# A change to a kernel

A Trainium2 kernel in Tile. Each change is traced through the code before it is run; then its result is given, and at the end why.

## The inputs

From the reference program:

~~~python
kernel_name = 'mk_adj_preln_d2_adj_512_d5d6c1'
def setup_inputs(seed: int = 0):
    np.random.seed(seed)
    _w = jnp.asarray
    def _rec_inputs():
        import jax
        import jax.numpy as jnp
        _gk = jax.random.key(seed)
        x = -0.0002928 + 1 * jax.random.normal(jax.random.fold_in(_gk, 1), (64, 256, 512), jnp.float32)
        _w = (1.0 + jnp.arange(256, dtype=jnp.float32)) ** -0.5
        _w = _w / _w.mean()
        _pij = jnp.clip(0.0625 * _w[:, None] * _w[None, :], 0.0, 1.0)
        _a = jax.random.uniform(jax.random.fold_in(_gk, 2), (256, 256)) < _pij
        _af = _a.astype(jnp.float32)
        adj = _af
        return x, adj
    x, adj = _rec_inputs()
    def _L0_gnn_setup():
        import jax, jax.numpy as jnp
        import numpy as np
        B, N, D, H = (4, 2048, 512, 8)
        HD = D // H
        key = jax.random.key(seed)
        ks = jax.random.split(key, 10)
        x = jax.random.normal(ks[0], (B, N, D), dtype=jnp.float32)
        adj = (jax.random.uniform(ks[1], (N, N)) < 0.1).astype(jnp.float32)
        s = 1.0 / np.sqrt(D)
        Wq = jax.random.normal(ks[2], (D, D), dtype=jnp.float32) * s
        Wk = jax.random.normal(ks[3], (D, D), dtype=jnp.float32) * s
        Wv = jax.random.normal(ks[4], (D, D), dtype=jnp.float32) * s
        Wo = jax.random.normal(ks[5], (D, D), dtype=jnp.float32) * s
        bq = jnp.zeros((D,), jnp.float32)
        bk = jnp.zeros((D,), jnp.float32)
        bv = jnp.zeros((D,), jnp.float32)
        bo = jnp.zeros((D,), jnp.float32)
        return {'x': x, 'adj': adj, 'Wq': Wq, 'bq': bq, 'Wk': Wk, 'bk': bk, 'Wv': Wv, 'bv': bv, 'Wo': Wo, 'bo': bo}
    _L0_gnn_all = _L0_gnn_setup()
    _L0_gnn_in = {k: v for k, v in _L0_gnn_all.items() if k in ('Wq', 'bq', 'Wk', 'bk', 'Wv', 'bv', 'Wo', 'bo', )}
    del _L0_gnn_all
    def _L1_gnn_setup():
        import jax, jax.numpy as jnp
        import numpy as np
        ALPHA = 0.2
        key = jax.random.key(seed)
        k0, k1, k2, k3 = jax.random.split(key, 4)
        B, N, C, F = (64, 1024, 512, 512)
        x = jax.random.normal(k0, (B, N, C), dtype=jnp.float32)
        W = jax.random.normal(k1, (C, F), dtype=jnp.float32) * (1.414 / np.sqrt(C + F))
        a = jax.random.normal(k2, (2 * F, 1), dtype=jnp.float32) * (1.414 / np.sqrt(2 * F + 1))
        beta = jnp.ones((1,), dtype=jnp.float32)
        mask = (jax.random.uniform(k3, (N, N)) < 0.3).astype(jnp.float32)
        return {'x': x, 'W': W, 'a': a, 'beta': beta, 'mask': mask}
    _L1_gnn_all = _L1_gnn_setup()
    _L1_gnn_in = {k: v for k, v in _L1_gnn_all.items() if k in ('W', 'a', 'beta', )}
    del _L1_gnn_all
    return {
        "x": x,
        "adj": adj,
        "L0_gnn_Wq": _L0_gnn_in["Wq"],
        "L0_gnn_bq": _L0_gnn_in["bq"],
        "L0_gnn_Wk": _L0_gnn_in["Wk"],
        "L0_gnn_bk": _L0_gnn_in["bk"],
        "L0_gnn_Wv": _L0_gnn_in["Wv"],
        "L0_gnn_bv": _L0_gnn_in["bv"],
        "L0_gnn_Wo": _L0_gnn_in["Wo"],
        "L0_gnn_bo": _L0_gnn_in["bo"],
        "L1_gnn_W": _L1_gnn_in["W"],
        "L1_gnn_a": _L1_gnn_in["a"],
        "L1_gnn_beta": _L1_gnn_in["beta"],
    }
~~~

## The kernel

This version passes the check below. Parts that the changes do not touch are left out, as marked.

~~~python
from contextlib import ExitStack
import concourse.bass as bass
import concourse.tile as tile
from concourse import mybir
from concourse.masks import make_identity
from concourse._compat import with_exitstack
F32 = mybir.dt.float32
I32 = mybir.dt.int32
AF = mybir.ActivationFunctionType
ALU = mybir.AluOpType
AX = mybir.AxisListType
ENG = mybir.EngineType
PSUM = bass.MemoryType.PSUM
P = 128
# ... lines 15 to 18 left out
def kernel_body(ctx: ExitStack, tc: tile.TileContext, x, adj, wq, bq, wk, bk, wv, bv, wo, bo, w, a, beta, out):
    nc = tc.nc
    B, N, D = x.shape
    H = 8
    HD = D // H
    HH = HD // 2
    NT = N // P
    DC = D // P
    QSCALE = 1.0 / 8.0
    NP = B // 2
    assert HD == 64 and N == 256 and D == 512 and B % 2 == 0 and NP > 4
    const = ctx.enter_context(tc.tile_pool(name="const", bufs=1))
# ... lines 31 to 37 stand in the diff
        return pools["ps"].tile([P, 512], F32, tag="ps", name=name, bufs=8)
    def two(ps):
        return ps.rearrange("p (j n) -> p j n", j=2)
    main = ExitStack()
    pools["sb"] = main.enter_context(tc.tile_pool(name="sb", bufs=1))
    pools["ps"] = main.enter_context(tc.tile_pool(name="ps", bufs=1, space=PSUM))
    XT, A, QK, V, PT, PP, OT, Y, H2, SC, ATT, ET = ({} for _ in range(12))
# ... lines 45 to 51 stand in the diff
    make_identity(nc, ident)
    ones = const.tile([P, P], F32, name="ones")
    nc.gpsimd.memset(ones, 1.0)
    mhalf = const.tile([P, 2 * NT], F32, name="mhalf")
    nc.gpsimd.memset(mhalf, -0.5)
    acc = const.tile([P, N], F32, name="acc")
    nc.gpsimd.memset(acc, 0.0)
    gsums = const.tile([P, B * NT], F32, name="gsums")
    def rows_in_order(src):
        return src.rearrange("(r c p) f -> r p c f", r=2, c=2)
    def wo_rows(src):
        return src.rearrange("(q i s d) f -> q i d s f", q=2, i=4, s=2, d=HH)
    def weight(name, src, permuted=False):
        raw = const.tile([P, 3, 2, N], F32, name=f"{name}_b")
        b12 = blk("set", f"{name}_b12")
        tt = const.tile([P, 4, 2, N], F32, name=f"{name}_t")
        def fetch(*which):
            for j in which:
                dst, r, f = ((raw[:, 0], 0, 0), (raw[:, 1], 1, 0), (b12, 0, 1), (raw[:, 2], 1, 1))[j]
                if permuted:
                    for i in range(4):
                        nc.sync.dma_start(dst[i * HH:(i + 1) * HH], wo_rows(src)[r, i, :, :, f * N:(f + 1) * N])
                else:
                    nc.sync.dma_start(dst, rows_in_order(src)[r, :, :, f * N:(f + 1) * N])
        b11, b21, b22 = (raw[:, i] for i in range(3))
        t1, t2, t3, t4 = (tt[:, i] for i in range(4))
        def sums():
# ... lines 79 to 82 left out
        return {1: b11, 2: b21, 3: b22, 4: t4, 5: t1, 6: t2, 7: t3}, b12, fetch, sums
    def column(name, src):
        t = const.tile([P, DC], F32, name=name)
        with nc.allow_non_contiguous_dma(reason="a bias, once"):
            nc.sync.dma_start(t, src.rearrange("(c p) -> p c", p=P))
        return t
    WQ, _, wq_fetch, wq_sums = weight("wq", wq)
    WK, _, wk_fetch, wk_sums = weight("wk", wk)
    wq_fetch(0)
    wk_fetch(0)
    load(0, 1)
# ... lines 94 to 100 left out
    WV, _, wv_fetch, wv_sums = weight("wv", wv)
    wv_fetch(*range(4))
    betai = const.tile([P, 3 * P], F32, name="betai")
    war = const.tile([P, 2, D], F32, name="war")
    maskT = const.tile([P, NT, N], F32, name="maskT")
    bo2 = const.tile([P, D], F32, name="bo2")
    def mask_rows():
        m = blk("e", "mask")
        nc.vector.tensor_scalar(m, adj_sb, -1.0, 1.0, ALU.mult, ALU.add)
        nc.scalar.activation(m, m, AF.Exp, scale=-1.0e9)
        return m
    def masks(m):
        ps = bank("maskt")
# ... lines 114 to 116 left out
        nc.vector.tensor_copy(maskT, ps)
    def along(ps, cols):
        for c, col in enumerate(cols):
            nc.tensor.transpose(ps[:, c * P:(c + 1) * P], col.to_broadcast([P, P]), ident)
    def project_b():
        WO, b12, fetch, sums = weight("wo", wo, True)
# ... lines 123 to 125 left out
        with nc.allow_non_contiguous_dma(reason="a bias, once"):
            bv_v = bv.rearrange("(q i s d) -> i d q s", q=2, i=4, s=2, d=HH)
# ... lines 128 to 137 left out
                        cbs.append(sb([P, 2, P], "rec", f"bvb_{c}"))
# ... lines 139 to 148 left out
    def project_a():
        blocks_w, b12, fetch, sums = weight("w", w)
        fetch(*range(4))
        sums()
# ... lines 153 to 157 left out
        for j in range(2):
            aj.append(sb([P, D], "y", f"a_{j}", BUFS["y"]))
            nc.sync.dma_start(aj[j], a[j * D:(j + 1) * D, 0].partition_broadcast(P))
        def part(n):
            if n < 4:
                j = n // 2
                for c in (2 * (n % 2), 2 * (n % 2) + 1):
                    for f in range(2):
                        b = ((WW[1], b12), (WW[2], WW[3]))[c // 2][f]
                        prod = sb([P, N], "rec", f"prod_{j}_{c}_{f}")
                        nc.vector.scalar_tensor_tensor(prod, b[:, c % 2, :], 1.0, aj[j][:, f * N:(f + 1) * N],
                                                       op0=ALU.mult, op1=ALU.mult, accum_out=wa[:, j, c, f:f + 1])
            elif n == 4:
                nc.vector.tensor_tensor(wa[:, :, :, 0], wa[:, :, :, 0], wa[:, :, :, 1], ALU.add)
                nc.gpsimd.memset(betai, 0.0)
                nc.vector.tensor_scalar(betai[:, P:2 * P], ident, bt, None, ALU.mult)
            else:
                for j in range(2):
                    ps = bank(f"pwa_{j}")
# ... lines 177 to 180 left out
    def stats(key, n, i, f, src):
        if key not in MV:
            MV[key] = (sb([P, n, 2, 6], f"st{n}", f"st_{key}"), sb([P, n, 2], f"mv{n}", f"mv_{key}"))
        nc.vector.bn_stats(MV[key][0][:, i, f, :], src)
    def scales(key, pieces):
        st, mv = MV.pop(key)
# ... lines 187 to 189 left out
        rstd = sb([P, n], f"rstd{n}", f"rstd_{key}")
        mr = sb([P, n], f"mr{n}", f"mr_{key}")
        nc.gpsimd.tensor_scalar(rstd, mv[:, :, 1], EPS, 1.0, ALU.add, ALU.mult)
        nc.gpsimd.tensor_tensor(rstd, rstd, mhalf[:, :n], ALU.pow)
        nc.gpsimd.tensor_tensor(mr, mv[:, :, 0], rstd, ALU.mult)
        return rstd, mr
    def minus(mr, key):
        n = mr.shape[1]
        nmr = sb([P, n], f"nmr{n}", f"nmr_{key}")
        nc.scalar.mul(nmr, mr, -1.0)
        return nmr
    class Unit:
        def __init__(self, name, mm):
            self.name, self.mm = name, mm
        def p(self, i):
            if i in (2, 3):
                self.mm(i, self.a if i == 2 else self.b, False)
                return
            ps = bank(f"{self.name}_p{i}")
            setattr(self, {1: "a", 4: "d", 5: "b", 6: "k", 7: "k"}[i], ps)
            self.mm(i, ps, True)
            if i == 1:
                self.u2 = blk("u", f"{self.name}_u2")
                nc.scalar.copy(self.u2, two(ps))
            if i == 6:
                nc.vector.tensor_tensor(self.u2, two(ps), self.u2, ALU.add)
            if i == 7:
                self.u3 = blk("u", f"{self.name}_u3")
                nc.vector.tensor_tensor(self.u3, two(ps), self.u2, ALU.add)
# ... lines 219 to 235 stand in the diff
        stats(f"x{p}", 2 * NT, i, 0, XT[2 * p + i // NT, i % NT])
    def x_normal(p, sc, i):
        xt = XT[2 * p + i // NT, i % NT]
        nc.scalar.activation(xt, xt, AF.Identity, bias=sc[1][:, i:i + 1], scale=sc[0][:, i:i + 1])
    def x_t_graph(p, gi):
        s = A.get(("h", p)) or blocks(("h", p), f"h{p}")
        s["ps"] = []
        g = 2 * p + gi
        for half in range(2):
            ps = bank(f"tr_{g}_{half}")
            s["ps"].append(ps)
            for c in range(2):
                for t in range(NT):
                    f0 = (2 * half + c) * P
                    nc.tensor.transpose(ps[:, c * N + t * P:c * N + (t + 1) * P], XT[g, t][:, f0:f0 + P], ident)
            dst = s[BLOCK[2 * gi + half]] = blk("set", f"h_{g}_{half}")
            nc.scalar.activation(dst, two(ps), AF.Relu)
        for t in range(NT):
            XT.pop((g, t))
    def x_31(p):
        def relu_of(ps):
            return lambda dst, op, other: nc.vector.scalar_tensor_tensor(dst, two(ps), 0.0, other, op0=ALU.max, op1=op)
        combine_31(A["h", p], *map(relu_of, A["h", p]["ps"]))
    def x_t(p):
        x_t_graph(p, 0)
        x_t_graph(p, 1)
        x_31(p)
    class UnitQK(Unit):
        def __init__(self, p, ft):
            s = A["h", p]
            self.pair, self.ft = p, ft
            def mm(i, ps, start):
                for j, wj in enumerate((WQ, WK)):
                    for c in range(2):
                        nc.tensor.matmul(ps[:, j * N:(j + 1) * N], wj[i][:, c, ft * P:(ft + 1) * P], s[i][:, c, :],
                                         start=(start and j == 0 and c == 0), stop=(c == 1), skip_group_check=True)
            super().__init__(f"qk_{p}_{ft}", mm)
        def new(self, gi, fh):
            d = 2 * fh + self.ft
            dst = QK[2 * self.pair + gi, d] = blk("qk", f"qk_{2 * self.pair + gi}_{d}")
            return dst, (bq_sb[:, d:d + 1], bk_sb[:, d:d + 1])
        def put11(self):
            dst, bias = self.new(0, 0)
            for j in range(2):
                nc.scalar.activation(dst[:, j, :], self.a[:, j * N:(j + 1) * N], AF.Identity, bias=bias[j])
        def put(self, gi, fh, ps, u):
            dst, bias = self.new(gi, fh)
            for j in range(2):
                nc.vector.scalar_tensor_tensor(dst[:, j, :], ps[:, j * N:(j + 1) * N], bias[j], u[:, j, :],
                                               op0=ALU.add, op1=ALU.add)
        def put2(self):
            self.put(1, 1, self.b, self.u3)
            self.put(1, 0, self.d, self.u3)
        def put12(self):
            self.put(0, 1, self.b, self.u2)
# ... lines 291 to 297 left out
    class UnitV(Unit):
        def __init__(self, p):
            self.pair = p
            super().__init__(f"v_{p}", nodes_mm(A["h", p], WV))
        def new(self, gi, fh):
            dst = V[2 * self.pair + gi, fh] = blk("v", f"v_{2 * self.pair + gi}_{fh}")
            return dst
        def put11(self):
            nc.scalar.copy(self.new(0, 0), two(self.a))
        def put2(self):
            nc.vector.tensor_tensor(self.new(1, 1), two(self.b), self.u3, ALU.add)
# ... lines 309 to 331 stand in the diff
            for k in range(NT):
                for i in range(4):
                    c0 = i * HD + s * HH
# ... lines 335 to 358 stand in the diff
        nc.sync.dma_start(r, x[g].rearrange("(t p) c -> p t c", p=P)[:, :, fh * N:(fh + 1) * N])
        nc.gpsimd.tensor_tensor(r, r, bo2[:, fh * N:(fh + 1) * N].unsqueeze(1).to_broadcast([P, 2, N]), ALU.add)
    class UnitO(Unit):
        def __init__(self, p):
            self.pair = p
            super().__init__(f"o_{p}", nodes_mm(A["o", p], WO))
        def put11(self):
            y = Y[2 * self.pair, 0]
            nc.vector.tensor_tensor(y, two(self.a), y, ALU.add)
        def put(self, gi, fh, ps, u):
            y = Y[2 * self.pair + gi, fh]
            nc.vector.tensor_tensor(two(ps), two(ps), u, ALU.add)
            nc.vector.tensor_tensor(y, two(ps), y, ALU.add)
        def put2(self):
            y = Y[2 * self.pair + 1, 1]
            nc.vector.tensor_tensor(two(self.k), two(self.b), self.u3, ALU.add)
            nc.vector.tensor_tensor(y, two(self.k), y, ALU.add)
            self.put(1, 0, self.d, self.u3)
        def put12(self):
            self.put(0, 1, self.b, self.u2)
# ... lines 379 to 385 stand in the diff
            for f in range(2):
                nc.scalar.activation(h2[t][:, f * N:(f + 1) * N], Y[g, f][:, t, :], AF.Relu, bias=nmr[:, t:t + 1],
                                     scale=rstd[:, t:t + 1])
    def node_sums(g, t):
        for j in range(2):
            pr = sb([P, D], "c", f"pr_{g}_{t}_{j}", BUFS["c"])
            nc.vector.scalar_tensor_tensor(pr, H2[g][t], 1.0, war[:, j, :], op0=ALU.mult, op1=ALU.mult,
                                           accum_out=SC[g][:, t, j:j + 1])
    def gat_scores(g):
        sc = SC.pop(g)
        ps = bank(f"pe_{g}")
        along(ps, [sc[:, t, 1:2] for t in range(NT)])
        e = ATT[g] = blk("e", f"e_{g}")
        for t in range(NT):
            nc.vector.scalar_tensor_tensor(e[:, t, :], ps[:, :N], sc[:, t, 0:1], adj_sb[:, t, :], op0=ALU.add,
                                           op1=ALU.mult)
        nc.vector.scalar_tensor_tensor(e, e, ALPHA, e, op0=ALU.mult, op1=ALU.max)
    def gat_exp(g):
        for t in range(NT):
            i = NT * g + t
            nc.scalar.activation(ATT[g][:, t, :], ATT[g][:, t, :], AF.Exp, accum_out=gsums[:, i:i + 1])
    def gat_divide(e, sums, name):
        rec = sb([P, NT], "grec", f"grec_{name}", 3)
        nc.vector.reciprocal(rec, sums)
        for t in range(NT):
            nc.vector.scalar_tensor_tensor(e[:, t, :], e[:, t, :], rec[:, t:t + 1],
                                           betai[:, (1 - t) * P:(3 - t) * P], op0=ALU.mult, op1=ALU.add)
    def gat_t(g):
        e = ATT.pop(g)
        ET[g] = blk("eT", f"eT_{g}")
        ps = bank(f"at_{g}")
        for k in range(NT):
            for t in range(NT):
                nc.tensor.transpose(ps[:, k * N + t * P:k * N + (t + 1) * P], e[:, t, k * P:(k + 1) * P], ident)
        nc.scalar.copy(ET[g], two(ps))
    def z_graph(p, gi):
        s = A.get(("z", p)) or blocks(("z", p), f"z{p}")
        h2, eT = H2.pop(2 * p + gi), ET.pop(2 * p + gi)
        s["ps"] = []
        for half in range(2):
            ps = bank(f"pz_{p}_{gi}_{half}")
            s["ps"].append(ps)
            for f in range(2):
                fs = slice((2 * half + f) * P, (2 * half + f + 1) * P)
                for k in range(NT):
                    nc.tensor.matmul(ps[:, f * N:(f + 1) * N], h2[k][:, fs], eT[:, k, :],
                                     start=(k == 0), stop=(k == NT - 1))
            dst = s[BLOCK[2 * gi + half]] = blk("set", f"z_{p}_{gi}_{half}")
            nc.scalar.copy(dst, two(ps))
    def gat_z(p):
        z_graph(p, 0)
        z_graph(p, 1)
        z_31(p)
    def z_31(p):
        s = A["z", p]
        def of(ps):
# ... lines 442 to 462 stand in the diff
            self.elu(0, 0, two(self.a))
        def put2(self):
# ... lines 465 to 471 stand in the diff
            self.elu(1, 1, self.c, self.c, step)
            self.elu(1, 0, two(self.d), None, step)
        def put12(self):
            nc.vector.tensor_tensor(two(self.b), two(self.b), self.u2, ALU.add)
            self.elu(0, 1, two(self.b))
        def put12_finish(self):
            g = 2 * self.pair
            y = Y.pop((g, 1))
            v, m, o = (blk("v", f"{c}_{g}_1") for c in "vmo")
            for t in range(NT):
                nc.vector.tensor_tensor(v[:, t, :], self.b[:, t * N:(t + 1) * N], self.u2[:, t, :], ALU.add)
                nc.scalar.activation(m[:, t, :], v[:, t, :], AF.Exp)
            for t in range(NT):
                nc.vector.scalar_tensor_tensor(o[:, t, :], v[:, t, :], 0.0, y[:, t, :], op0=ALU.max, op1=ALU.add)
            for t in range(NT):
                nc.vector.scalar_tensor_tensor(o[:, t, :], m[:, t, :], 1.0, o[:, t, :], op0=ALU.min, op1=ALU.add)
                nc.sync.dma_start(out[g, t * P:(t + 1) * P, N:], o[:, t, :])
    def products(u, *which):
        for i in which:
            u.p(i)
            if i == 2:
                u.put11()
            if i == 5:
                u.put2()
            if i == 3:
                u.put12()
    SCALE = {}
    def x_scales(p):
        SCALE["x", p] = scales(f"x{p}", 1)
    def x_normals(p, *which):
        if 0 in which:
            rstd, mr = SCALE["x", p]
            SCALE["x", p] = rstd, minus(mr, f"x{p}")
        for i in which:
# ... lines 506 to 513 left out
    def y_scales(p):
        SCALE["y", p] = scales(f"y{p}", 2)
    def y_normal(p, gi):
        if gi == 1:
            rstd, mr = SCALE["y", p]
            SCALE["y", p] = rstd, minus(mr, f"y{p}")
        normal(2 * p + gi, *(c[:, NT * gi:NT * (gi + 1)] for c in SCALE["y", p]))
    def y_sums(p, gi, *which):
        for t in which:
            node_sums(2 * p + gi, t)
# ... lines 524 to 531 stand in the diff
        combine_4(s)
    flag = const.tile([1, 1], I32, name="flag")
    def in_range():
        bad = sb([P, 3], "bad", "bad", 1)
        for j, (src, op, bound) in enumerate(((acc, ALU.is_le, SAFE), (gsums, ALU.is_le, SAFE),
                                              (gsums, ALU.is_ge, 1.0 / SAFE))):
            ok = sb([P, N], "rec", f"ok_{j}")
            nc.vector.tensor_scalar(ok[:, :src.shape[-1]], src, bound, None, op)
            nc.vector.tensor_reduce(bad[:, j:j + 1], ok[:, :src.shape[-1]], AX.X, ALU.min)
        nc.vector.tensor_scalar(bad, bad, -1.0, 1.0, ALU.mult, ALU.add)
        return bad
    def count(bad):
        ps = bank("count")
        nc.tensor.matmul(ps[:1, :3], ones[:, :1], bad, start=True, stop=True)
# ... lines 546 to 548 left out
    def start():
        warm = bank("warm")
        for i in range(32):
            nc.tensor.transpose(warm[:, i % 4 * P:(i % 4 + 1) * P], ident, ident)
        def normals(g):
            for t in range(NT):
                stats(f"x0{g}", NT, t, 0, XT[g, t])
            rstd, mr = scales(f"x0{g}", 1)
            nmr = minus(mr, f"x0{g}")
            for t in range(NT):
                nc.scalar.activation(XT[g, t], XT[g, t], AF.Identity, bias=nmr[:, t:t + 1], scale=rstd[:, t:t + 1])
# ... lines 560 to 562 left out
        ua, ub, uv = UnitQK(0, 0), UnitQK(0, 1), UnitV(0)
        ua.p(1)
        wq_sums()
        ub.p(1)
# ... lines 567 to 569 left out
        combine_24(A["h", 0])
        load(1)
        wo_blocks, shift = project_b()
        products(ua, 2)
        products(ub, 2)
        m = mask_rows()
        products(ua, 4, 6)
        wv_sums()
        products(ua, 7, 5)
        products(ub, 4)
        products(ua, 3)
        for i in range(2 * NT):
            x_stats(1, i)
        x_scales(1)
        products(ub, 6)
        masks(m)
        products(ub, 7, 5)
# ... lines 587 to 671 stand in the diff
        x_normals(p + 1, 2, 3)
        uo.p(4)
# ... lines 674 to 773 stand in the diff
        uo.p(1)
        uo.p(4)
        y_sums(p - 1, 0, 0)
        combine_24(A["o", p])
        y_sums(p - 1, 0, 1)
        return uw, uo
    def end(uw, uo):
# ... lines 781 to 789 stand in the diff
        uw.finish(1, 0, nc.gpsimd)
        uw.finish(0, 1, nc.gpsimd)
        products(uo, 7)
        divide(p - 1)
        products(uo, 5)
        y_stats(g1, NT, 0, g1, 1)
        y_stats(g1, NT, 0, g1, 0)
# ... lines 797 to 817 stand in the diff
        gat_divide(ATT[g1], gsums[:, NT * g1:NT * g1 + NT], g1)
        uw.p(2)
        gat_scores(g0)
        gat_exp(g0)
        uw.p(7)
        gat_t(g1)
        uw.put11()
        uw.p(5)
        uw.put2_sums()
        combine_4(z)
# ... lines 828 to 836 stand in the diff
        uw.finish(0, 1, nc.gpsimd)
        bad = in_range()
        ps = A["z", p]["ps"]
        z_graph(p, 0)
# ... lines 841 to 847 stand in the diff
        uw.p(7)
        uw.p(5)
        uw.put2_sums()
        uw.p(2)
        uw.put2_elu()
        uw.put11()
        uw.finish(1, 1, nc.gpsimd)
        uw.finish(1, 0, nc.gpsimd)
        uw.finish(0, 0, nc.gpsimd)
        count(bad)
        uw.p(3)
        uw.put12_finish()
# ... lines 860 to 870 stand in the diff
        nmax = sb([P, NT], "gmax", f"gmax_{g}", 3)
        ssum = sb([P, NT], "gsum", f"gsum_{g}", 3)
        nc.vector.tensor_reduce(nmax, e, AX.X, ALU.max, negate=True)
        for t in range(NT):
            nc.scalar.activation(e[:, t, :], e[:, t, :], AF.Exp, bias=nmax[:, t:t + 1],
                                 accum_out=ssum[:, t:t + 1])
# ... lines 877 to 883 stand in the diff
            stats("fx", NT, t, 0, xt[:, t, :])
        rstd, mr = scales("fx", 1)
        nmr = minus(mr, "fx")
        for t in range(NT):
            nc.scalar.activation(xn[:, t, :], xt[:, t, :], AF.Identity, bias=nmr[:, t:t + 1], scale=rstd[:, t:t + 1])
        hT = sb([P, DC, N], "hT", "fhT", 1)
        for t in range(NT):
            ps = bank(f"ftr_{t}")
            for c in range(DC):
                nc.tensor.transpose(ps[:, c * P:(c + 1) * P], xn[:, t, c * P:(c + 1) * P], ident)
            nc.scalar.activation(hT[:, :, t * P:(t + 1) * P], ps.rearrange("p (c q) -> p c q", c=DC), AF.Relu)
        qk = []
        for j, bias in enumerate((bq_sb, bk_sb)):
            qk.append(sb([P, DC, N], f"qk{j}", f"fqk{j}", 1))
            for d in range(DC):
                ps = bank(f"fqk_{j}_{d}")
# ... lines 900 to 902 left out
                nc.scalar.activation(qk[j][:, d, :], ps[:, :N], AF.Identity, bias=bias[:, d:d + 1])
        v = sb([P, NT, D], "v", "fv", 1)
        for t in range(NT):
            ps = bank(f"fv_{t}")
# ... lines 907 to 910 left out
        for q in range(2):
            pts = []
            for i in range(4):
                hs = slice((i % 2) * HD, (i % 2 + 1) * HD)
                ps = bank(f"fsc_{q}_{i}")
                for t in range(NT):
                    nc.tensor.matmul(ps[:, t * N:(t + 1) * N], qk[0][hs, 2 * q + i // 2, t * P:(t + 1) * P],
                                     qk[1][hs, 2 * q + i // 2, :], start=True, stop=True)
                s = sb([P, NT, N], "s", f"fs_{q}_{i}", 2)
                nc.vector.scalar_tensor_tensor(s, two(ps), QSCALE, mask, op0=ALU.mult, op1=ALU.add)
                nmax = sb([P, NT], "nmax", f"fnmax_{q}_{i}", 2)
                ssum = sb([P, NT], "ssum", f"fssum_{q}_{i}", 2)
                nc.vector.tensor_reduce(nmax, s, AX.X, ALU.max, negate=True)
                for t in range(NT):
                    nc.scalar.activation(s[:, t, :], s[:, t, :], AF.Exp, bias=nmax[:, t:t + 1],
                                         accum_out=ssum[:, t:t + 1])
                nc.vector.reciprocal(ssum, ssum)
                nc.vector.tensor_tensor(s, s, ssum.unsqueeze(2).to_broadcast([P, NT, N]), ALU.mult)
                pts.append(sb([P, NT, N], "pt", f"fpt_{q}_{i}", 4))
                ps = bank(f"fat_{q}_{i}")
# ... lines 931 to 934 left out
                nc.vector.tensor_copy(pts[i], two(ps))
            ps = weigh(v[:, :, q * N:(q + 1) * N], pts, f"f{q}")
            nc.vector.tensor_copy(oT[:, 2 * q:2 * q + 2, :], two(ps))
        nc.gpsimd.tensor_tensor(xt, xt, bo2.unsqueeze(1).to_broadcast([P, NT, D]), ALU.add)
        for f in range(2):
            Y["f", f] = sb([P, NT, N], f"y{f}", f"fy{f}", 1)
            for t in range(NT):
                ps = bank(f"fo_{t}_{f}")
# ... lines 943 to 945 left out
                nc.vector.tensor_tensor(Y["f", f][:, t, :], ps[:, :N], xt[:, t, f * N:(f + 1) * N], ALU.add)
        for f in range(2):
            y_stats("f", NT, 0, "f", f)
        rstd, mr = scales("yf", 2)
        normal("f", rstd, minus(mr, "fy"))
# ... lines 951 to 953 left out
        gat_t("f")
        h2, eT = H2.pop("f"), ET.pop("f")
        zT = sb([P, DC, N], "zT", "fzT", 1)
        for f in range(DC):
            ps = bank(f"fz_{f}")
# ... lines 959 to 975 left out
    with tc.If(again > 0):
        with ExitStack() as st:
            pools["sb"] = st.enter_context(tc.tile_pool(name="fsb", bufs=1))
            pools["ps"] = st.enter_context(tc.tile_pool(name="fps", bufs=1, space=PSUM))
# ... lines 980 to 1018 left out
~~~

## The check

Each version is built for the chip and then run in the instruction-level simulator with its race detector on. The run must end, and the outputs must be finite and agree with the reference within bounds. A version can fail by a data race, a semaphore race, a deadlock, NaN or inf, wrong values, a read of memory that it has not written, or a refusal by the build. The simulator fills memory that was never written with NaN and refuses most reads of bytes that still belong to an earlier tile. Tile gives a tile its slot at its first write; tiles of one tag take their slots in the order in which the code first writes them, while other ready work may be reordered; a deadlock over slots is found when the kernel is built.

## Change 1, to the kernel above

~~~diff
--- before.py
+++ after.py
@@ -31,7 +31,7 @@
     pools = {}
     def sb(shape, tag, name, bufs=2):
         return pools["sb"].tile(shape, F32, tag=tag, name=name, bufs=bufs)
-    BUFS = {"set": 13, "qk": 8, "v": 4, "pt": 4, "xt": 4, "y": 8, "h2": 4, "e": 2, "eT": 2, "m": 2, "c": 3, "u": 4}
+    BUFS = {"set": 13, "qk": 8, "v": 4, "pt": 8, "x": 4, "y": 6, "e": 2, "eT": 2, "m": 2, "c": 3, "u": 4}
     def blk(tag, name):
         return sb([P, 2, N], tag, name, BUFS[tag])
     def bank(name):
@@ -45,7 +45,7 @@
     def load(p, *which):
         for g in [2 * p + gi for gi in which or (0, 1)]:
             for t in range(NT):
-                XT[g, t] = sb([P, D], "xt", f"x_{g}_{t}", BUFS["xt"])
+                XT[g, t] = sb([P, D], "x", f"x_{g}_{t}", BUFS["x"])
                 nc.sync.dma_start(XT[g, t], x[g, t * P:(t + 1) * P, :])
     load(0, 0)
     ident = const.tile([P, P], F32, name="ident")
@@ -219,17 +219,16 @@
     def blocks(key, name):
         s = A[key] = {"name": name}
         return s
-    def combine_31(s, a21, a22, tag="set"):
-        s["tag"] = tag
-        s[7] = blk(tag, f"s3_{s['name']}")
+    def combine_31(s, a21, a22):
+        s[7] = blk("set", f"s3_{s['name']}")
         a21(s[7], ALU.subtract, s[1])
-        s[5] = blk(tag, f"s1_{s['name']}")
-        a22(s[5], ALU.add, s["a21"])
+        s[5] = s.pop("a21")
+        a22(s[5], ALU.add, s[5])
     def combine_2(s):
-        s[6] = blk(s["tag"], f"s2_{s['name']}")
+        s[6] = blk("set", f"s2_{s['name']}")
         nc.vector.tensor_tensor(s[6], s[5], s[1], ALU.subtract)
     def combine_4(s):
-        s[3] = blk(s["tag"], f"s4_{s['name']}")
+        s[3] = blk("set", f"s4_{s['name']}")
         nc.vector.tensor_tensor(s[3], s[2], s[6], ALU.subtract)
     BLOCK = (1, 2, "a21", 4)
     def x_stats(p, i):
@@ -309,23 +308,24 @@
             nc.vector.tensor_tensor(self.new(1, 0), two(self.d), self.u3, ALU.add)
         def put12(self):
             nc.vector.tensor_tensor(self.new(0, 1), two(self.b), self.u2, ALU.add)
-    def scores(b, q, between=None):
-        pss = [bank(f"sc_{b}_{q}_{i}") for i in range(4)]
-        for pair in range(2):
-            qk = QK.pop((b, 2 * q + pair))
-            for k in range(NT):
-                for h in range(2):
-                    hs = slice(h * HD, (h + 1) * HD)
-                    nc.tensor.matmul(pss[2 * pair + h][:, k * N:(k + 1) * N], qk[hs, 1, k * P:(k + 1) * P],
-                                     qk[hs, 0, :], start=True, stop=True)
-        for i in range(4):
-            pt = PT[b, q, i] = blk("pt", f"pt_{b}_{q}_{i}")
-            nc.scalar.activation(pt, two(pss[i]), AF.Exp, scale=QSCALE)
-            nc.gpsimd.tensor_tensor(pt, pt, maskT, ALU.mult)
-            pp = PP[b, q, i] = sb([P, N], "pp", f"pp_{b}_{q}_{i}", 4)
-            nc.gpsimd.tensor_tensor(pp, pt[:, 0, :], pt[:, 1, :], ALU.add)
-            if between and i in between:
-                between[i]()
+    def scores(b, between={}):
+        for q in range(2):
+            pss = [bank(f"sc_{b}_{q}_{i}") for i in range(4)]
+            for pair in range(2):
+                qk = QK.pop((b, 2 * q + pair))
+                for k in range(NT):
+                    for h in range(2):
+                        hs = slice(h * HD, (h + 1) * HD)
+                        nc.tensor.matmul(pss[2 * pair + h][:, k * N:(k + 1) * N], qk[hs, 1, k * P:(k + 1) * P],
+                                         qk[hs, 0, :], start=True, stop=True)
+            for i in range(4):
+                pt = PT[b, q, i] = blk("pt", f"pt_{b}_{q}_{i}")
+                nc.scalar.activation(pt, two(pss[i]), AF.Exp, scale=QSCALE)
+                nc.gpsimd.tensor_tensor(pt, pt, maskT, ALU.mult)
+                pp = PP[b, q, i] = sb([P, N], "pp", f"pp_{b}_{q}_{i}", 8)
+                nc.gpsimd.tensor_tensor(pp, pt[:, 0, :], pt[:, 1, :], ALU.add)
+                if (q, i) in between:
+                    between[q, i]()
     def weigh(v, pts, name):
         ps = bank(f"av_{name}")
         for s in range(2):
@@ -335,24 +335,25 @@
                     nc.tensor.matmul(ps[i * HH:(i + 1) * HH, s * N:(s + 1) * N], v[:, k, c0:c0 + HH],
                                      pts[i][:, k, :], start=(k == 0), stop=(k == NT - 1))
         return ps
-    def values(b, q):
-        ps = weigh(V.pop((b, q)), [PT.pop((b, q, i)) for i in range(4)], f"{b}_{q}")
-        sums = bank(f"sm_{b}_{q}")
-        for i in range(4):
-            nc.tensor.matmul(sums[i * HH:(i + 1) * HH, :N], ones[:, :HH], PP.pop((b, q, i)), start=True, stop=True)
-        rec = sb([P, N], "rec", f"rec_{b}_{q}")
-        nc.vector.reciprocal(rec, sums[:, :N])
-        nc.vector.tensor_tensor(acc, sums[:, :N], acc, ALU.add)
-        OT[b, q] = blk("set", f"oT_{b}_{q}")
-        nc.vector.tensor_tensor(OT[b, q], two(ps), rec.unsqueeze(1).to_broadcast([P, 2, N]), ALU.mult)
-        return lambda: nc.gpsimd.tensor_tensor(acc, acc, rec, ALU.add)
-    def o_blocks(p, tag="set"):
+    def values(b):
+        for q in range(2):
+            ps = weigh(V.pop((b, q)), [PT.pop((b, q, i)) for i in range(4)], f"{b}_{q}")
+            sums = bank(f"sm_{b}_{q}")
+            for i in range(4):
+                nc.tensor.matmul(sums[i * HH:(i + 1) * HH, :N], ones[:, :HH], PP.pop((b, q, i)), start=True, stop=True)
+            rec = sb([P, N], "rec", f"rec_{b}_{q}")
+            nc.vector.reciprocal(rec, sums[:, :N])
+            nc.vector.tensor_tensor(acc, sums[:, :N], acc, ALU.add)
+            OT[b, q] = blk("set", f"oT_{b}_{q}")
+            nc.vector.tensor_tensor(OT[b, q], two(ps), rec.unsqueeze(1).to_broadcast([P, 2, N]), ALU.mult)
+            nc.vector.tensor_tensor(acc, acc, rec, ALU.add)
+    def o_blocks(p):
         s = blocks(("o", p), f"o{p}")
         for i, (gi, q) in zip(BLOCK, ((0, 0), (0, 1), (1, 0), (1, 1))):
             s[i] = OT.pop((2 * p + gi, q))
         def of(src):
             return lambda dst, op, other: nc.gpsimd.tensor_tensor(dst, src, other, op)
-        combine_31(s, of(s["a21"]), of(s[4]), tag)
+        combine_31(s, of(s["a21"]), of(s[4]))
     def residual(p, gi, fh, tag):
         g = 2 * p + gi
         r = Y[g, fh] = blk(tag, f"y_{g}_{fh}")
@@ -379,7 +380,7 @@
     def y_stats(key, n, i, g, fh):
         for t in range(NT):
             stats(f"y{key}", n, i + t, fh, Y[g, fh][:, t, :])
-    def normal(g, rstd, nmr, tag="h2"):
+    def normal(g, rstd, nmr, tag="x"):
         h2 = H2[g] = [sb([P, D], tag, f"h2_{g}_{t}", BUFS[tag]) for t in range(NT)]
         SC[g] = sb([P, NT, 2], "s12", f"s12_{g}", 3)
         for t in range(NT):
@@ -442,21 +443,23 @@
             return lambda dst, op, other: nc.vector.tensor_tensor(dst, two(ps), other, op)
         combine_31(s, *map(of, s["ps"]))
     class UnitW(Unit):
-        def __init__(self, p, tags=("m", "c")):
-            self.pair, self.o, self.tags = p, {}, tags
+        def __init__(self, p, tag=None):
+            self.pair, self.o, self.tag = p, {}, tag
             super().__init__(f"w_{p}", nodes_mm(A.pop(("z", p)), WW))
         def elu(self, gi, fh, src, o=None, step=None):
             g = 2 * self.pair + gi
             if not step:
-                m = blk(self.tags[0] if (gi, fh) != (0, 0) else "m", f"m_{g}_{fh}")
+                m = blk(self.tag or "m", f"m_{g}_{fh}")
                 nc.scalar.activation(m, src, AF.Relu, scale=-1.0)
                 nc.scalar.activation(m, m, AF.Exp, scale=-1.0)
-                self.o[gi, fh] = (o or blk(self.tags[1], f"o_{g}_{fh}"), m)
+                y = Y.pop((g, fh))
+                self.o[gi, fh] = (y if self.tag else o or blk("c", f"o_{g}_{fh}"), m, y)
             if step is not False:
-                nc.vector.scalar_tensor_tensor(self.o[gi, fh][0], src, 0.0, Y.pop((g, fh)), op0=ALU.max, op1=ALU.add)
+                o, m, y = self.o[gi, fh]
+                nc.vector.scalar_tensor_tensor(o, src, 0.0, y, op0=ALU.max, op1=ALU.add)
         def finish(self, gi, fh, eng):
             g = 2 * self.pair + gi
-            o, m = self.o[gi, fh]
+            o, m, _ = self.o[gi, fh]
             eng.tensor_tensor(o, o, m, ALU.add)
             nc.sync.dma_start(out[g].rearrange("(t p) c -> p t c", p=P)[:, :, fh * N:(fh + 1) * N], o)
         def put11(self):
@@ -465,7 +468,7 @@
             self.put2_sums()
             self.put2_elu()
         def put2_sums(self):
-            self.c = blk(self.tags[1], f"o_{2 * self.pair + 1}_1")
+            self.c = blk(self.tag or "c", f"o_{2 * self.pair + 1}_1")
             nc.vector.tensor_tensor(self.c, two(self.b), self.u3, ALU.add)
             nc.vector.tensor_tensor(two(self.d), two(self.d), self.u3, ALU.add)
         def put2_elu(self, step=None):
@@ -524,8 +527,8 @@
     def divide(p):
         for g in (2 * p + 1, 2 * p):
             gat_divide(ATT[g], gsums[:, NT * g:NT * (g + 1)], g)
-    def residuals(p, tag="y"):
-        for gi, fh in ((0, 0), (1, 1), (1, 0), (0, 1)):
+    def residuals(p, which, tag="y"):
+        for gi, fh in which:
             residual(p, gi, fh, tag)
     def combine_24(s):
         combine_2(s)
@@ -587,85 +590,80 @@
         x_normals(1, *range(2 * NT))
         uv.p(1)
         products(ub, 3)
-        scores(0, 0)
+        scores(0)
         shift(0)
         products(uv, 4, 6)
         shift(1)
         products(uv, 2, 7, 5)
         shift(2)
+        x_t(1)
+        load(2)
         products(uv, 3)
+        combine_24(A["h", 1])
         return wo_blocks
     def first():
-        add = values(0, 0)
-        scores(0, 1, {1: add})
-        x_t(1)
-        load(2)
-        s = A["h", 1]
-        ua, ub, uv = UnitQK(1, 0), UnitQK(1, 1), UnitV(1)
-        ua.p(1)
-        combine_24(s)
-        products(ua, 4, 6)
+        values(0)
+        scores(1)
+        residuals(0, ((0, 0), (1, 1), (1, 0), (0, 1)))
+        ua, ub = UnitQK(1, 0), UnitQK(1, 1)
+        products(ua, 1, 4, 6)
         prods = project_a()
         prods(0)
-        products(ua, 2, 7)
-        add = values(0, 1)
-        scores(1, 0, {1: add})
-        residuals(0)
-        products(ua, 5)
+        products(ua, 2, 7, 5)
         ub.p(1)
         prods(1)
-        products(ub, 4)
         products(ua, 3)
-        products(ub, 6)
+        products(ub, 4, 6)
         prods(2)
-        products(ub, 2)
-        add = values(1, 0)
-        scores(1, 1, {1: add})
         products(ub, 7, 5)
-        uv.p(1)
-        products(ub, 3)
         prods(3)
+        products(ub, 2, 3)
         prods(4)
-        products(uv, 4)
+        values(1)
+        scores(2)
+        o_blocks(0)
+        uv = UnitV(1)
+        products(uv, 1, 4)
         for i in range(2 * NT):
             x_stats(2, i)
-        add = values(1, 1)
         x_scales(2)
-        scores(2, 0, {1: add})
-        o_blocks(0)
-        products(uv, 6, 2)
+        products(uv, 6, 2, 7, 5)
         x_normals(2, *range(2 * NT))
-        products(uv, 7, 5)
         prods(5)
+        uo = UnitO(0)
+        uo.p(1)
         products(uv, 3)
         combine_24(A["o", 0])
-        uo = UnitO(0)
-        uo.p(1)
-        uo.p(4)
-        add = values(2, 0)
-        scores(2, 1, {1: add})
-        products(uo, 6, 2)
+        products(uo, 4, 6, 2, 7)
         return uo
     def first_half(p):
-        g0, g1 = 2 * p, 2 * p + 1
+        uv = UnitV(p)
+        products(uv, 1, 4)
+        gat_t(2 * p - 3)
+        gat_t(2 * p - 4)
+        products(uv, 6, 2, 7, 5)
+        gat_z(p - 2)
+        load(p + 1)
+        residuals(p - 1, ((0, 0), (1, 1)))
+        products(uv, 3)
+        combine_24(A["z", p - 2])
         uw = UnitW(p - 2)
-        uw.p(1)
+        products(uw, 1, 4, 6)
         x_stats(p + 1, 0)
         x_stats(p + 1, 1)
-        uw.p(4)
+        products(uw, 2, 7)
         x_stats(p + 1, 2)
         x_stats(p + 1, 3)
-        products(uw, 6, 2, 7, 5)
+        products(uw, 5)
         uw.finish(0, 0, nc.gpsimd)
         o_blocks(p - 1)
         x_scales(p + 1)
-        add = values(g0, 0)
-        scores(g0, 1, {1: add})
+        residuals(p - 1, ((1, 0), (0, 1)))
+        uo = UnitO(p - 1)
+        uo.p(1)
         uw.p(3)
         combine_2(A["o", p - 1])
         x_normals(p + 1, 0, 1)
-        uo = UnitO(p - 1)
-        uo.p(1)
         uw.finish(1, 1, nc.vector)
         uw.put12()
         uw.finish(1, 0, nc.vector)
@@ -674,100 +672,81 @@
         combine_4(A["o", p - 1])
         uo.p(6)
         uw.finish(0, 1, nc.vector)
-        products(uo, 2)
+        products(uo, 2, 7)
         return uo
     def second_half(p, uo):
         g0, g1 = 2 * p, 2 * p + 1
-        products(uo, 7)
         y_stats_0(p - 1)
         products(uo, 5)
         x_t(p + 1)
-        if p + 2 < NP:
-            load(p + 2)
         products(uo, 3)
-        combine_2(A["h", p + 1])
-        add = values(g0, 1)
+        values(g0)
+        combine_24(A["h", p + 1])
         y_stats_1(p - 1)
         y_stats_2(p - 1)
-        combine_4(A["h", p + 1])
-        scores(g1, 0, {1: lambda: (add(), y_scales(p - 1))})
+        scores(g1, {(0, 2): lambda: y_scales(p - 1)})
         ua, ub = UnitQK(p + 1, 0), UnitQK(p + 1, 1)
-        products(ua, 1, 4)
+        products(ua, 1, 4, 6)
         y_normal(p - 1, 1)
-        products(ua, 6)
+        products(ua, 2)
         y_sums(p - 1, 1, 0, 1)
-        products(ua, 2)
         y_normal(p - 1, 0)
         products(ua, 7, 5)
         y_sums(p - 1, 0, 0)
-        add = values(g1, 0)
-        scores(g1, 1, {1: add})
+        ub.p(1)
         products(ua, 3)
         y_sums(p - 1, 0, 1)
-        products(ub, 1, 4, 6)
+        products(ub, 4, 6)
         gat_scores(g1 - 2)
-        products(ub, 2)
         gat_exp(g1 - 2)
+        ub.p(7)
         gat_scores(g0 - 2)
         gat_exp(g0 - 2)
-        products(ub, 7)
+        products(ub, 5)
         divide(p - 1)
-        products(ub, 5)
-        add = values(g1, 1)
-        scores(g1 + 1, 0, {1: add})
-        if p == NP - 2:
-            o_blocks(p, "xt")
-        residuals(p)
-        uv = UnitV(p + 1)
-        uv.p(1)
-        gat_t(g1 - 2)
-        gat_t(g0 - 2)
-        products(ub, 3)
-        products(uv, 4, 6, 2, 7, 5)
-        if p == NP - 2:
-            return uv
-        gat_z(p - 1)
-        products(uv, 3)
-        combine_24(A["z", p - 1])
-    def last(uv):
+        products(ub, 2, 3)
+        values(g1)
+        scores(g1 + 1)
+    def last():
         p = NP - 1
         g0, g1 = 2 * p, 2 * p + 1
+        uv = UnitV(p)
+        products(uv, 1, 4)
+        gat_t(g1 - 4)
+        gat_t(g0 - 4)
+        products(uv, 6, 2, 7, 5)
+        gat_z(p - 2)
+        products(uv, 3)
+        o_blocks(p - 1)
+        residuals(p - 1, ((0, 0), (1, 1), (1, 0), (0, 1)), "qk")
+        combine_24(A["z", p - 2])
+        values(g0)
+        scores(g1)
         combine_24(A["o", p - 1])
-        add = values(g0, 0)
-        scores(g0, 1, {1: add})
-        products(uv, 3)
         uo = UnitO(p - 1)
         products(uo, 1, 4, 6, 2, 7)
         y_stats_0(p - 1)
-        add = values(g0, 1)
-        scores(g1, 0, {1: add})
         products(uo, 5)
         y_stats_1(p - 1)
-        gat_z(p - 2)
+        uw = UnitW(p - 2, "set")
+        uw.p(1)
         products(uo, 3)
         y_stats_2(p - 1)
         y_scales(p - 1)
-        combine_24(A["z", p - 2])
-        add = values(g1, 0)
-        scores(g1, 1, {0: lambda: y_normal(p - 1, 1), 1: add})
-        uw = UnitW(p - 2, ("pt", "xt"))
-        products(uw, 1, 4)
+        residuals(p, ((0, 0), (1, 1), (1, 0), (0, 1)), "qk")
+        products(uw, 4)
+        y_normal(p - 1, 1)
+        products(uw, 6)
         y_sums(p - 1, 1, 0, 1)
-        products(uw, 6)
         y_normal(p - 1, 0)
         products(uw, 2, 7)
         uw.finish(0, 0, nc.gpsimd)
-        residual(p, 0, 0, "qk")
+        uw.p(5)
+        uw.put2_sums()
+        values(g1)
+        o_blocks(p)
         gat_scores(g1 - 2)
         gat_exp(g1 - 2)
-        uw.p(5)
-        uw.put2_sums()
-        add = values(g1, 1)
-        o_blocks(p)
-        residual(p, 1, 1, "qk")
-        residual(p, 1, 0, "qk")
-        residual(p, 0, 1, "qk")
-        add()
         uw.put2_elu(False)
         uw.p(3)
         uo = UnitO(p)
@@ -781,9 +760,9 @@
         p = NP - 1
         g0, g1 = 2 * p, 2 * p + 1
         products(uo, 2)
+        uo.p(6)
         gat_scores(g0 - 2)
         gat_exp(g0 - 2)
-        uo.p(6)
         uw.put2_elu(True)
         uw.put12()
         uw.finish(1, 1, nc.gpsimd)
@@ -797,21 +776,21 @@
         rstd, mr = scales(f"y{g1}", 2)
         gat_t(g1 - 2)
         gat_t(g0 - 2)
-        normal(g1, rstd, minus(mr, f"y{g1}"), "qk")
+        normal(g1, rstd, minus(mr, f"y{g1}"), "v")
         y_stats(g0, NT, 0, g0, 0)
         products(uo, 3)
         y_stats(g0, NT, 0, g0, 1)
         rstd, mr = scales(f"y{g0}", 2)
         z_graph(p - 1, 0)
         z_graph(p - 1, 1)
-        normal(g0, rstd, minus(mr, f"y{g0}"), "qk")
+        normal(g0, rstd, minus(mr, f"y{g0}"), "v")
         y_sums(p, 1, 0, 1)
         gat_scores(g1)
         z_31(p - 1)
         gat_exp(g1)
         z = A["z", p - 1]
         combine_2(z)
-        uw = UnitW(p - 1, ("pt", "xt"))
+        uw = UnitW(p - 1, "pt")
         products(uw, 1, 4)
         y_sums(p, 0, 0, 1)
         products(uw, 6)
@@ -828,9 +807,9 @@
         uw.finish(0, 0, nc.gpsimd)
         z_graph(p, 1)
         gat_divide(ATT[g0], gsums[:, NT * g0:NT * g0 + NT], g0)
-        uw.put2_elu()
         uw.p(3)
         gat_t(g0)
+        uw.put2_elu()
         uw.put12()
         uw.finish(1, 1, nc.gpsimd)
         uw.finish(1, 0, nc.gpsimd)
@@ -841,7 +820,7 @@
         A["z", p]["ps"] = ps
         z_31(p)
         combine_24(A["z", p])
-        uw = UnitW(p, ("pt", "xt"))
+        uw = UnitW(p, "pt")
         uw.p(1)
         uw.p(4)
         uw.p(6)
@@ -860,11 +839,10 @@
     with tc.manual_schedule(engines={ENG.PE, ENG.DVE, ENG.Activation, ENG.Pool}):
         WO = start()
         WW = {}
-        uo = first()
-        second_half(1, uo)
+        second_half(1, first())
         for p in range(2, NP - 1):
-            uv = second_half(p, first_half(p))
-        end(*last(uv))
+            second_half(p, first_half(p))
+        end(*last())
     def shifted_scores(g):
         gat_scores(g)
         e = ATT[g]
@@ -877,7 +855,7 @@
         gat_divide(e, ssum, g)
     main.close()
     def general(src, dst, W, mask):
-        xt = sb([P, NT, D], "x", "fx", 1)
+        xt = sb([P, NT, D], "fx", "fx", 1)
         nc.sync.dma_start(xt, src)
         xn = sb([P, NT, D], "xn", "fxn", 1)
         for t in range(NT):
~~~

### Trace

1. The hunks in order.
 - `BUFS`: "pt" 4 to 8; "xt" and "h2" merged into "x" with 4; "y" 8 to 6; "set" stays 13. `load` uses "x".
 - `combine_31`: `s[5]` takes over the "a21" tile in place; the `tag` argument goes, so all combinations use "set".
 - `scores`/`values`: a whole graph per call (both q), "pp" 4 to 8, `acc` added on DVE.
 - `o_blocks`: always "set". `normal` defaults to "x".
 - `UnitW`: one `tag`; with it, the output is written in place over the `Y` tile.
 - `residuals`: takes a list. `start`, `first`, `first_half`, `second_half`, `last`, `end`: new order. `normal` in `end` uses "v".
 - `general`: its input tag becomes "fx".

2. Space. "pt" grows by 4 × 2 KiB and "pp" by 4 × 1 KiB, so +12 KiB. "xt" plus "h2" goes from 16 to 8 KiB and "y" from 16 to 12 KiB, so −12 KiB. The sum is zero. In the fallback pool, "fx" is 4 KiB and "x" is 4 × 2 KiB, where "x" and "h2" held the same sizes.

3. Does the in-place `s[5]` lose a value still needed? `a21(s[7], ALU.subtract, s[1])` reads block a21 (for o) or PSUM (for h and z) first; then `a22(s[5], ALU.add, s[5])` overwrites it elementwise at the same address. For o, `of(s["a21"])` is evaluated before `s.pop("a21")`. Later users are `combine_2` and p(5), which want the sum. Closed. A combined set of blocks is now seven tiles: 1, 2, 5, 4, 7, 6, 3.

4. The `UnitW.elu` triple. With `step=False` it makes m, pops `Y` and stores (o, m, y); with `True` it reads the triple back; with `None` it does both. With a tag, o is y, and `scalar_tensor_tensor(o, src, 0.0, y, ...)` runs elementwise in place. Each y is popped once. `finish` unpacks three. These operands close.

5. "x", 4 slots. Start: x_0 and x_1 fill four; `load(1)` and then `load(2)` each follow the transposes that free the tiles (`x_t(1)` stands before `load(2)`). `second_half(1)`: `x_t(2)` frees four, and `y_normal(0, 1)` and `y_normal(0, 0)` take two each. `first_half(2)`: `gat_z(0)` reads those, then `load(3)`. Last trip: `second_half(30)` consumes pair 31 and writes h2 of pair 29; `last` reads it in `gat_z(29)` before `y_normal(30, ...)`. Four suffice.

6. "pt", "pp", "v", "qk" and "y".
 - `scores(b)` writes 8 pt and 8 pp, and every call after the first follows `values(b-1)`, whose matmuls free them.
 - `UnitV(p)` follows `values` of both graphs of p−1.
 - In `last`, `residuals(p - 1, ..., "qk")` comes before `scores(63)`, but `scores(62)` ended `second_half(30)`, so four of the eight qk slots are free. The next four residuals follow `scores(63)`.
 - For "y", `first` uses four residuals and two `a_j` tiles, six in all. `first_half(2)` takes two more once the `a_j` are read, and the other two after `products(uw, 5)`, when three of pair 0 are free.
 
 All fit.

7. "set", 13 slots, early and steady trips.
 - `first`: h1 has 7, OT of graphs 0 and 1 are 4, and `o_blocks(0)` adds one, making 12, before `UnitV(1)` frees blocks.
 - `first_half(p)` begins with h_p 7 plus OT 4 = 11. After products 1, 4, 6, 2, 7, 5 only h[3] is left, so 5. `gat_z` adds 4 + 1 = 10; p(3) leaves 9; `combine_24(A["z", p - 2])` makes 11. `UnitW` products 1, 4, 6, 2, 7, 5 then free six before `o_blocks(p - 1)` adds one.
 - `second_half(p)` ends with h_{p+1} 7 + OT 4 = 11.
 
 The steady trips fit.

8. "set" in `last`, p = 31. Entry: h_31 7 + OT(60), OT(61) 4 = 11. After `products(uv, 6, 2, 7, 5)`: h[3] + 4 = 5. `gat_z(29)`: +5 = 10. `products(uv, 3)`: 9. `o_blocks(30)` writes s[7]: 10. `combine_24(A["z", p - 2])` writes two: 12, that is z_29 with seven and o_30 with five (1, 2, 5, 4, 7). Then `values(g0)` writes `OT[b, q] = blk("set", ...)` for q = 0 (13) and q = 1 (the fourteenth). Who frees a slot for the fourteenth?

9. z_29 is read only by `UnitW(p - 2, "set")`, whose `uw.p(1)` stands after `products(uo, 1, 4, 6, 2, 7)` and `products(uo, 5)`. o_30 is read on PE by that same `uo`. Everything runs inside `tc.manual_schedule(engines={ENG.PE, ENG.DVE, ENG.Activation, ENG.Pool})`, so each of these engines follows the written order. DVE stops at OT(62,1). PE is not stopped at once: it issues `scores(63)` (one bank is still held by av_62_1, and ACT drains the score banks into pt slots that `values(62)` freed), then uo.p(1) and uo.p(4). The read in p(4) is the last of o[4], so one slot comes free and OT(62,1) gets it. The first suspicion closes there.

10. Next on DVE is `combine_24(A["o", p - 1])`, whose `combine_2` does `s[6] = blk("set", ...)`. Live now: z_29 seven, o_30 four (1, 2, 5, 7), OT(62) two = 13. Another slot is needed. o[1] was read by uo.p(1), but `tensor_tensor(s[6], s[5], s[1], ALU.subtract)` itself reads it, so it cannot be free first. o[2], o[5] and o[7] await uo.p(2), p(5) and p(7) on PE. z_29 awaits uw.p(1) and later. OT(62) awaits `o_blocks(p)` and its unit, later still. PE's next instruction after p(4) is p(6), whose matmuls read s[6]. So PE waits for DVE to write s[6], and DVE waits for PE to go past p(6). That is a cycle, with no other reader able to free a tile.

11. Could a count be off? The only tiles that could have left are h_31's and o[4], and they are already counted as gone; in-place s[5] is counted as one tile. The replaced code sent these o blocks to "xt" through `o_blocks(p, "xt")` and ran `combine_24` of o before z was formed; both went with the diff. The remaining `end` changes come later: `normal(..., "v")` follows `values(63)`, after whose reads the four v slots are free.

12. Weighing. Operands, space and the other tags hold. `last` needs a fourteenth "set" tile for s[6] of o_30 while thirteen are held, by readers ordered behind it or, for o[1], by its own read. With the engines' order fixed this is met on every schedule and should show while building, as a deadlock over slots. The residual doubt is whether the ordered schedule lets later PE work for z_29 move ahead; the printed engine list speaks against it.

Verdict before the run: it deadlocks (chance of passing: 12 in 100).

### Result

The version deadlocked.

~~~text
DeadlockException: Deadlock detected!
Tile s2_o30_22347 (needed by I-22348, InstTensorTensor from kernel.py::229) is waiting for a slot of tag 'set' of pool 'sb' (bufs=13); all of that tag's slots are held by oT_60_0_21725, oT_60_1_21753, oT_61_0_22022, oT_62_0_22252, oT_62_1_22280, s2_z29_22223, s3_o30_22208, s3_z29_22199, s4_z29_22225, z_29_0_0_22176, z_29_0_1_22183, z_29_1_0_22190, z_29_1_1_22197.
If the tiles on a line above must be live at the same time, raise bufs= for their tag or give some of them another tag.
  line 992, in kernel: with _tile.TileContext(nc) as tc:
~~~

## Trying a fix

Step 10 found it. s2_o30 is the fourteenth tile; the thirteen listed holders are seven of z29, including s2_z29 and s4_z29, four of o30 and two of graph 62. The early `combine_24(A["z", p - 2])` brings two tiles no reader needs yet; deferring it supplies room.

~~~diff
--- before.py
+++ after.py
@@ -720,5 +720,4 @@
         o_blocks(p - 1)
         residuals(p - 1, ((0, 0), (1, 1), (1, 0), (0, 1)), "qk")
-        combine_24(A["z", p - 2])
         values(g0)
         scores(g1)
@@ -729,4 +728,5 @@
         products(uo, 5)
         y_stats_1(p - 1)
+        combine_24(A["z", p - 2])
         uw = UnitW(p - 2, "set")
         uw.p(1)
~~~

Before `combine_24(A["o", p - 1])` the count is now twelve. s2_o30 takes the thirteenth slot; s4_o30 takes o[1]'s or o[4]'s, since uo.p(1) and uo.p(4) need neither new block. Before `UnitW`, z has five, graph 62 two, and o[3] one: eight, then ten. Later m, c and o_31 tiles stay below thirteen. The combination still precedes the constructor that pops z. An unprinted line or a later fault in `end` remains the risk. Chance of passing: 80 in 100.

The patched version passed the check.

The run bears out the forecast: the moved combination leaves slots for s2_o30 and s4_o30, and no later fault showed. The patch cures the fault; it only moves two subtractions to a later place in the written order of DVE. It gives up combining z_29 before `values(g0)`, so those two DVE subtractions can no longer be done ahead of the work on o_30. All changed tags stay. No printed place calls for the same mend. The patched version was not run on a chip.

## Why change 1 failed

The rule is Tile's: a tile keeps its slot until its last use is done, and a write that waits for a slot is deadlocked when every use that could free one must itself come after that write, by an engine's fixed order or through data.

The replaced code was protected twice: `o_blocks(p, "xt")` in `second_half(30)` put the four combinations of o_30 outside "set", and `combine_24(A["o", p - 1])` stood first in `last`, before z_29 was formed.

On a chip. The build stops while the instructions are being ordered, so no program exists and nothing reaches a chip.

The trace in hindsight. The forecast of the trace was right, by the true cause, and step 10 decided it. Step 9 rightly closed step 8's suspicion: the slot that `uo.p(4)` frees serves the fourteenth tile counted there.

One slip, in step 9: z_29 "is read only by" `UnitW`. `combine_24(A["z", p - 2])` also reads four of its blocks, `s[5]`, `s[1]`, `s[2]` and `s[6]`, but earlier, so the count stands. Step 11's "these o blocks" is too wide as well: `o_blocks(p, "xt")` moved only the combinations, since `values` wrote the OT tiles to "set" in the replaced code too.

The result settles the doubt in step 12: later PE work on z_29 did not move ahead to free a slot. The patched version passed, so no second fault lay behind this one for the check.

To carry over. When a change merges tags and reorders phases under a fixed engine order, count the live tiles of each tag at every new write in every trip, the last one included. Where the slots are full, check whether every use that would free one is ordered behind that write, on its engine or through data.
